# A change to a kernel

A Trainium2 kernel in raw Bass. Each change is traced through the code before it is run; then its result is given, and at the end why.

## The inputs

From the reference program:

~~~python
kernel_name = 'mk_gnn_ffn_d2_gnn_r32_7d6529'
~~~

The reference program's inputs, by name, type and shape:

~~~text
x: float32 [512, 512]
src: int32 [16384]
dst: int32 [16384]
edge_attr_16: float32 [16384, 16]
edge_weight: float32 [16384]
L0_gnn_Wq: float32 [512, 512]
L0_gnn_bq: float32 [512]
L0_gnn_Wk: float32 [512, 512]
L0_gnn_bk: float32 [512]
L0_gnn_Wv: float32 [512, 512]
L0_gnn_bv: float32 [512]
L0_gnn_Wo: float32 [512, 512]
L0_gnn_bo: float32 [512]
L0_gnn_We: float32 [16, 8]
L0_gnn_be: float32 [8]
L0_ffn_router_w: float32 [512, 8]
L0_ffn_router_b: float32 [8]
L0_ffn_gate_up_proj: float32 [8, 512, 2048]
L0_ffn_gate_up_proj_bias: float32 [8, 2048]
L0_ffn_down_proj: float32 [8, 1024, 512]
L0_ffn_down_proj_bias: float32 [8, 512]
L1_gnn_ln_gamma: float32 [512]
L1_gnn_ln_beta: float32 [512]
L1_gnn_cheb_W: float32 [5, 512, 512]
L1_gnn_cheb_b: float32 [512]
L1_gnn_lin_W: float32 [512, 512]
L1_gnn_lin_b: float32 [512]
L1_ffn_Wr: float32 [8, 512]
L1_ffn_br: float32 [8]
L1_ffn_W1: float32 [8, 512, 1024]
L1_ffn_b1: float32 [8, 1024]
L1_ffn_W2: float32 [8, 1024, 512]
L1_ffn_b2: float32 [8, 512]
~~~

## The kernel

This version passes the check below. Parts that the changes do not touch are left out, as marked.

~~~python
from contextlib import ExitStack
import concourse.bass as bass
from concourse import mybir
from concourse.alu_op_type import AluOpType as ALU
ACT = mybir.ActivationFunctionType
F32 = mybir.dt.float32
F16 = mybir.dt.float16
I32 = mybir.dt.int32
U32 = mybir.dt.uint32
AX_X = mybir.AxisListType.X
P = 128
X_SCALE = 16.0
W_SCALE = 256.0
XW_BACK = 1.0 / (X_SCALE * W_SCALE)
# ... lines 15 to 17 left out
B_SCALE = 64.0
LN_EPS = 1e-5
SHARE = 4096.0
class Chain:
    def __init__(self, eng, sem):
        self.eng, self.sem, self.base, self.k = eng, sem, 0, 0
    def add(self, ins):
        self.k += 1
        ins.then_inc(self.sem, 1)
    def link(self, ins):
        self.k += 1
        ins.then_inc(self.sem, 1)
        self.eng.wait_ge(self.sem, self.base + self.k)
def build_network(nc, a, out):
    N, D = a["x"].shape
# ... lines 33 to 39 stand in the diff
    GP = P // GN
    NE = a["router_b"].shape[0]
    J = a["chunks0"].shape[1]
    W = 64
    S = 160
    TAIL = S - P
    MORE = 2 * N // (S + 1)
    PASSES = NE + MORE
# ... lines 48 to 50 left out
    with ctx:
        def sb(name, shape, dt):
            return ctx.enter_context(nc.sbuf_tensor(name, shape, dt))
        def sem(name):
            return ctx.enter_context(nc.semaphore(name))
        KB = 256
        r_stage = sb("r_stage", [P, 24 * KB], F32)
        r_split = sb("r_split", [P, 48 * KB], F32)
        r_gnn = sb("r_gnn", [P, 48 * KB], F32)
        r_work = sb("r_work", [P, 28 * KB], F32)
        r_mid = sb("r_mid", [P, 16 * KB], F32)
        x_sb = sb("x_sb", [P, T, D], F32)
# ... lines 63 to 65 left out
        def view(region, start_kb, n, dt, pattern=None, **sizes):
            per = 2 if dt == F16 else 1
            ap = region[:, int(start_kb * KB):int(start_kb * KB) + n // per]
            if dt != F32:
                ap = ap.bitcast(dt)
            return ap.rearrange(pattern, **sizes) if pattern else ap
        xT_hi = view(r_xT, 0, K * N, F16, "p (k n) -> p k n", k=K)
        xT_lo = view(r_xT, 4, K * N, F16, "p (k n) -> p k n", k=K)
# ... lines 74 to 85 stand in the diff
        qkvo_hi = [view(r_gnn, 8 * m, K * D, F16, "p (k n) -> p k n", k=K) for m in range(4)]
        qkvo_lo = [view(r_gnn, 8 * m + 4, K * D, F16, "p (k n) -> p k n", k=K) for m in range(4)]
        v_sb = view(r_mid, 0, T * D, F32, "p (t d) -> p t d", t=T)
        score = view(r_mid, 8, T * P, F32, "p (t k h) -> p t k h", t=T, k=GN)
        iota_i = view(r_mid, 10, N, F32).bitcast(I32)
        eb_f = view(r_mid, 12, C * H, F32, "p (c h) -> p c h", h=H)
        dl_hot = view(r_gnn, 32, C * GN, F16, "p (c g) -> p c g", g=GN)
        eb_hi = view(r_gnn, 36, C * H, F16, "p (c h) -> p c h", h=H)
# ... lines 94 to 100 stand in the diff
        w_f = view(r_gnn, 47, C, F32)
        src_r = view(r_mid, 8, P, F32)
        dst_r = view(r_mid, 8.5, P, F32)
        rel_r = view(r_mid, 9, P, F32)
        GC = 4
# ... lines 106 to 141 left out
        bk_lo = view(r_work, 4, T * D, F16, "p (t d) -> p t d", t=T)
        xT_f = [view(r_work, 2 * k, N, F32) for k in range(K)]
        out_t = [view(r_work, 16 + 2 * t, D, F32) for t in range(T)]
        iota_n = sb("iota_n", [P, N], F16)
# ... lines 146 to 151 stand in the diff
        base_i = view(r_lap, 3, C, F32)[0:1, :].bitcast(I32)
        flag_f = sb("flag_f", [1, 2], F32)
        flag_i = sb("flag_i", [1, 1], I32)
        src_f = view(r_lap, 0, C, F32)
        dst_f = view(r_lap, 0.5, C, F32)
# ... lines 157 to 169 left out
        has = sb("has", [P, T], F32)
        ndinv = sb("ndinv", [P, T], F32)
        dinv = sb("dinv", [P, T], F32)
        cols = sb("cols", [P, 4, K], F32)
        rows = [view(r_mid, 0.5 * i, P, F32) for i in range(2)]
        cb_bc = sb("cb_bc", [P, D], F32)
        lb_bc = sb("lb_bc", [P, D], F32)
        rt_raw = [sb(f"rt_raw{f}", [P, K, NE], F32) for f in range(2)]
        rt_hi = [sb(f"rt_hi{f}", [P, K, NE], F16) for f in range(2)]
        rt_lo = [sb(f"rt_lo{f}", [P, K, NE], F16) for f in range(2)]
        rt_b = [sb(f"rt_b{f}", [P, NE], F32) for f in range(2)]
        cols_of = [2 * J + K, J + K]
        bias = [sb(f"bias{f}", [P, PASSES, cols_of[f]], F32) for f in range(2)]
        bias_sel = [view(r_work, 24, MORE * cols_of[f] * NE, F32, "p (i c e) -> p i c e", i=MORE, c=cols_of[f])
                    for f in range(2)]
        b_out = [view(r_mid, 1 + 2 * f, D, F32)[0:NE, :] for f in range(2)]
# ... lines 186 to 196 left out
        before_me = sb("before_me", [P, P], F16)
# ... lines 198 to 201 left out
        slot_id = sb("slot_id", [P, 2], F32)
# ... lines 203 to 222 left out
        list_f = sb("list_f", [1, 24], F32)
        list_i = [sb(f"list_i{f}", [1, 24], I32) for f in range(2)]
        x_dram = [nc.dram_tensor(f"x_dram{f}", [N + 1 + S, D], F32, kind="Internal").ap() for f in range(2)]
        pb = [ctx.enter_context(nc.psum_tensor(f"pb{i}", [P, 512], F32)) for i in range(8)]
        rows_psum = sem("rows_psum")
        rows_read = sem("rows_read")
        x_in = sem("x_in")
        edges_in = sem("edges_in")
        edge_rows = sem("edge_rows")
        edge_cols = sem("edge_cols")
        base_ready = sem("base_ready")
        attr_in = sem("attr_in")
        wraw_in = [sem(f"wraw_in{m}") for m in range(4)]
        small_in = sem("small_in")
        tables = sem("tables")
        iota_step = sem("iota_step")
        dch = sem("dve_chain")
        ach = sem("act_chain")
# ... lines 241 to 249 stand in the diff
        xlo_ready = sem("xlo_ready")
        qw_hi = sem("qw_hi")
        qw_lo = sem("qw_lo")
        qk_psum = sem("qk_psum")
        qk_ready = sem("qk_ready")
        v_psum = sem("v_psum")
        v_ready = sem("v_ready")
        score_psum = sem("score_psum")
        score_read = sem("score_read")
# ... lines 259 to 279 left out
        lapf_ready = sem("lapf_ready")
        laphi_ready = sem("laphi_ready")
        laplo_ready = sem("laplo_ready")
        rt_split = sem("rt_split")
        rt_split_lo = sem("rt_split_lo")
        rt_psum = sem("rt_psum")
        rt_logit = sem("rt_logit")
        rt_exp = sem("rt_exp")
# ... lines 288 to 293 stand in the diff
        xnhi_ready = sem("xnhi_ready")
        xnlo_ready = sem("xnlo_ready")
# ... lines 296 to 299 left out
        cheb_lo = sem("cheb_lo")
# ... lines 301 to 354 left out
        ex = [Expert(f) for f in range(2)]
        AHEAD = 4
        LAG = 3
        block = ctx.enter_context(nc.Block())
        def bc(ap, pos, n):
            shape = list(ap.shape)
            u = ap.unsqueeze(pos)
            shape.insert(pos, n)
            return u.to_broadcast(shape)
# ... lines 364 to 386 left out
        def _(sp):
            sp.dma_start(x_sb[:, :, :], a["x"].rearrange("(t p) d -> p t d", p=P)).then_inc(x_in, 16)
            for dst, name in ((src_i, "src"), (dst_i, "dst"), (w_f, "edge_weight")):
                sp.dma_start(dst, a[name].rearrange("(c p) -> c p", p=P)).then_inc(edges_in, 16)
            for m, name in enumerate(("Wq", "Wk", "Wv", "Wo")):
                sp.dma_start(w_raw[m].rearrange("p (k n) -> p k n", k=K),
# ... lines 393 to 400 stand in the diff
                    sp.wait_ge(x.whi, e * J + (c - 3))
                    sp.wait_ge(x.wlo, e * J + (c - 3))
                s = chunks[x.f].rearrange("e j p n -> p e j n")[:, bass.ds(w, 1), c:c + 1, :]
                sp.dma_start(x.stage(c), s.rearrange("p e j n -> p (e j n)")).then_inc(x.w_in[c % 4], 16)
            def load_matrix(m):
                sp.dma_start(cheb_raw[m], a["cheb_lin"][m].rearrange("(k p) n -> p k n", p=P)).then_inc(cheb_in[m], 16)
            def keep_x(f):
                rows = x_dram[f][1:N + 1, :].rearrange("(t p) d -> p t d", p=P)
                for t in range(T):
                    sp.dma_start(rows[:, t, :], x_sb[:, t, :]).then_inc(x_kept[f], 16)
                for s, n in enumerate((P, TAIL)):
                    o = N + 1 + s * P
                    sp.dma_start(x_dram[f][o:o + n, :], x_sb[0:n, 0, :]).then_inc(x_kept[f], 16)
# ... lines 414 to 463 left out
        def _(pool):
# ... lines 465 to 471 left out
            nc.gpsimd.affine_select(out=mask[:, :], in_=mask[:, :], compare_op=ALU.is_ge, fill=0.0,
                                    base=0, pattern=[[-GN, GP]], channel_multiplier=1).then_inc(iota_step, 1)
            pool.wait_ge(iota_step, 4)
            nc.gpsimd.affine_select(out=mask[:, :], in_=mask[:, :], compare_op=ALU.is_ge, fill=0.0,
                                    base=GN - 1, pattern=[[GN, GP]], channel_multiplier=-1).then_inc(tables, 1)
            nc.gpsimd.tensor_copy(iota_n[:, :], iota_i).then_inc(tables, 1)
# ... lines 478 to 483 left out
            nc.gpsimd.tensor_copy(slot_id[:, :], slot_i[:, :]).then_inc(tables, 1)
            def inv_sqrt(n):
                pool.wait_ge(var_ready, n + 1)
# ... lines 487 to 500 stand in the diff
            nc.gpsimd.iota(node_i[:, :], pattern=[[P, T]], base=1, channel_multiplier=1).then_inc(rank_step, 1)
# ... lines 502 to 551 left out
        def _(act):
# ... lines 553 to 561 left out
            for f, name in enumerate(("router_w", "WrT")):
                act.dma_start(rt_raw[f][:, :, :], a[name].rearrange("(k p) e -> p k e", p=P)).then_inc(small_in, 16)
            for f, name in enumerate(("down_bias", "b2")):
                act.dma_start(b_out[f], a[name]).then_inc(small_in, 16)
            def x_hi(n):
                for k in range(K):
                    act.wait_ge(xt_psum, K * n + k + 1)
                    nc.scalar.activation(xT_hi[:, k, :], pb[4 + k][:, :], ACT.Copy, scale=X_SCALE)\
                        .then_inc(xhi_ready, 1)
            def node_hi(f):
                act.wait_ge(xn_ready, T * (2 if f == 0 else 4))
                for t in range(T):
                    nc.scalar.activation(xn_hi[:, t, :], xn[:, t, :], ACT.Copy, scale=X_SCALE)\
                        .then_inc(xnhi_ready, 1)
            def weight_hi(x, e, c):
                act.wait_ge(x.w_in[c % 4], e * 32 + (c // 4 + 1) * 16)
# ... lines 578 to 598 stand in the diff
            def sources(i, b, free):
# ... lines 600 to 603 left out
                for c in range(AC):
                    one = bass.ds(i * (2 * GC) + (b * GC + c), 1)
                    nc.scalar.activation(src_off[:, c, :], iota_n[:, :], ACT.Abs, bias=src_neg[:, one])\
                        .then_inc(off_ready, 1)
                for c in range(AC):
                    act.wait_ge(off_ready, i * (2 * AC) + (b * AC + c + 1))
# ... lines 610 to 616 stand in the diff
                for b in range(2):
                    sources(i, b, True)
            act.wait_ge(scatter_psum, 1)
            act.wait_ge(score_psum, T)
# ... lines 621 to 624 left out
            nc.scalar.activation(score, score, ACT.Exp).then_inc(exp_ready, 1)
# ... lines 626 to 649 left out
            def act_hi(x, s, j, early):
# ... lines 651 to 653 left out
                nc.scalar.activation(ah_b[j % 4], ac_b[j % 2], ACT.Copy,
                                     scale=X_SCALE * XW_BACK if x.f == 0 else X_SCALE).then_inc(x.ahi, 1)
            def expert_step(x, e, j, par, first=False):
# ... lines 657 to 662 stand in the diff
                        act.wait_ge(x.act, s - 1)
                    nc.scalar.activation(gl_b[b], x.hid_bank(0, b), ACT.Gelu_apprx_sigmoid,
                                         bias=at_expert(bias[0], e, j), scale=XW_BACK).then_inc(x.gate, 1)
                else:
                    if not (first and j < 2):
                        act.wait_ge(x.alo, s - 1)
                    nc.scalar.activation(ac_b[b], x.hid_bank(0, b), ACT.Gelu, bias=at_expert(bias[1], e, j),
# ... lines 670 to 680 stand in the diff
                    weigh(x, e - 1)
            def turn_in(x, p):
                act.wait_ge(x.down, (p + 1) * J)
                for d in range(2):
                    nc.scalar.activation(yT[:, d, :], out_bank(d), ACT.Identity,
                                         bias=at_expert(bias[x.f], p, x.out_col + d), scale=XW_BACK / SHARE)\
# ... lines 687 to 693 left out
            def gathered_hi(x, e, par):
                for i in range(2):
                    act.wait_ge(x.xg_psum, e * 4 + (i + 1))
                    nc.scalar.activation(xg_hi[par][:, 2 * i:2 * i + 2, :],
                                         pb[4 + i][:, :].rearrange("p (k n) -> p k n", k=2)[:, :, 0:S],
                                         ACT.Copy).then_inc(x.xghi, 1)
            def experts(f):
# ... lines 701 to 711 left out
                    expert_step(x, NE - 1, j, 1)
# ... lines 713 to 718 stand in the diff
                turn_in(x, last)
                weigh(x, last)
                return last
            def cheb_part_hi(n):
                m = CHEB_ORDER[n]
                act.wait_ge(cheb_in[m], 16)
                if m in (2, 1):
                    act.wait_ge(cheb_lo, K * (4 - m))
                elif m == 0:
                    act.wait_ge(laplo_ready, T)
                elif m == K + 1:
                    act.wait_ge(cheb_lo, K * 4)
# ... lines 731 to 763 left out
        def _(dve):
# ... lines 765 to 785 left out
            def x_lo(n):
                for k in range(K):
                    dve.wait_ge(xhi_ready, K * n + k + 1)
                    V.scalar_tensor_tensor(xT_lo[:, k, :], pb[4 + k][:, :], X_SCALE, xT_hi[:, k, :], ALU.mult,
                                           ALU.subtract).then_inc(xlo_ready, 1)
            def node_lo(f):
                for t in range(T):
                    dve.wait_ge(xnhi_ready, T * f + t + 1)
                    V.scalar_tensor_tensor(xn_lo[:, t, :], xn[:, t, :], X_SCALE, xn_hi[:, t, :], ALU.mult,
                                           ALU.subtract).then_inc(xnlo_ready, 1)
            def weight_lo(x, e, c):
# ... lines 797 to 807 stand in the diff
            ch.link(V.tensor_reduce(span[:, 0:1], dst_r, AX_X, ALU.min))
# ... lines 809 to 824 stand in the diff
            V.tensor_copy(base_i[:, :], pb[1][0:1, 0:C])
# ... lines 826 to 831 stand in the diff
            V.tensor_copy(w_l16[:, :], w_lo[:, :])
# ... lines 833 to 894 stand in the diff
                at = bass.ds(i * (2 * GC) + b * GC, GC)
                if windowed:
                    V.tensor_tensor(rel_hot[b], bc(iota_n[:, 0:W], 1, GC), bc(rel_h[:, at], 2, W), ALU.is_equal)\
# ... lines 898 to 921 left out
            dve.wait_ge(score_psum, T)
# ... lines 923 to 926 left out
            with dve.Else():
# ... lines 928 to 934 stand in the diff
                        flat[:, 2 * i:2 * i + 2, :],
                        pb[4 + i][:, :].rearrange("p (t s q) -> p t s q", t=2, s=2)[:, :, s, :],
                        1.0 / EB_SCALE, flat[:, 2 * i:2 * i + 2, :], ALU.mult, ALU.add)
                    ch.link(ins)
            by_head = score.rearrange("p t k h -> p t h k")
            ch.link(V.tensor_reduce(hmax[:, :, :], by_head, AX_X, ALU.max))
            V.tensor_tensor(score, score, bc(hmax[:, :, :], 2, GN), ALU.subtract).then_inc(logits_ready, 1)
# ... lines 942 to 945 left out
            def spread(t):
                if t >= 2:
                    dve.wait_ge(probT_psum, t - 1)
                V.tensor_tensor(prob[t % 2], bc(score[:, t, :, :].rearrange("p k h -> p h k"), 2, GP),
                                bc(bc(mask[:, :], 1, H), 3, GN), ALU.mult).then_inc(prob_ready, 1)
# ... lines 951 to 955 left out
            def project(t):
                dve.wait_ge(proj_psum, t + 1)
                ins = V.scalar_tensor_tensor(x_sb[:, t, :], pb[2 + t % 2][:, :], XW_BACK, x_sb[:, t, :], ALU.mult,
                                             ALU.add)
                ins.then_inc(x1_ready, 1)
# ... lines 961 to 965 left out
            for t in range(T + 2):
                if t < T:
# ... lines 968 to 975 stand in the diff
            ch.link(V.tensor_tensor(dinv[:, :], dinv[:, :], has[:, :], ALU.mult))
            V.tensor_scalar(ndinv[:, :], dinv[:, :], -2.0 * LAP_SCALE, None, ALU.mult)
            for t in range(T):
                V.tensor_scalar(diag[:, t, :], ident[:, :], dinv[:, t:t + 1], None, ALU.mult).then_inc(diag_ready, 1)
# ... lines 980 to 1019 left out
            def find_more(f):
                counts = pb[2][:, 3 * T * NE:(3 * T + 1) * NE]
                for m in range(3):
                    ins = V.tensor_scalar(over[:, m, :], counts, float(S * (m + 1)), None, ALU.is_gt)
                    (ch.add if m < 2 else ch.link)(ins)
            def list_codes(f):
# ... lines 1026 to 1029 left out
                for m in range(3):
                    ins = V.tensor_scalar(step8[:, :, m], code[:, :], NE * (m + 1) - 0.5, None, ALU.is_gt)
                    (ch.add if m < 2 else ch.link)(ins)
                ch.link(V.tensor_reduce(depth[:, :], step8[:, :, :], AX_X, ALU.add))
            def list_experts(f):
                ch.add(V.tensor_scalar(base8[:, :], depth[:, :], float(S), float(S), ALU.mult, ALU.add))
                ch.add(V.tensor_scalar(list_f[:, 0:8], first8[0:1, :], 1.0, None, ALU.min))
                ch.link(V.scalar_tensor_tensor(xe[:, :], depth[:, :], -float(NE), code[:, :], ALU.mult, ALU.add))
                ch.add(V.tensor_reduce(list_f[:, 16:17], list_f[:, 0:8], AX_X, ALU.add))
# ... lines 1039 to 1045 stand in the diff
                ch.link(V.tensor_reduce(placep[:, :, NE:PASSES], xsel[:, :, :, :], AX_X, ALU.add))
                ch.link(V.tensor_tensor(placep[:, :, NE:PASSES], placep[:, :, NE:PASSES], bc(base8[:, 0:MORE], 1, T),
                                        ALU.subtract))
            def list_shares(f):
                ch.link(V.tensor_tensor(xsel[:, :, :, :], bc(comb[:, :, :], 2, MORE), bc(is_xe[:, :, :], 1, T),
                                        ALU.mult))
                ch.link(V.tensor_reduce(combp[:, :, NE:PASSES], xsel[:, :, :, :], AX_X, ALU.add))
                split_shares(NE, PASSES)
# ... lines 1054 to 1061 stand in the diff
                for t in range(T):
                    ins = V.tensor_scalar(to_slot[:, t, :], iota_n[:, 0:S], at_pass(placep, t, e), None,
                                          ALU.is_equal)
                ins.then_inc(x.slot_ready, 1)
# ... lines 1066 to 1098 left out
            def laplacian(t):
                dve.wait_ge(dinv_psum, T)
                V.scalar_tensor_tensor(lap_f[t], adj[:, t, :], ndinv[:, t:t + 1], pb[3][:, :], ALU.mult, ALU.mult)\
                    .then_inc(lapf_ready, 1)
# ... lines 1103 to 1107 left out
            def act_lo(x, s, j):
                dve.wait_ge(x.ahi, s + 1)
                V.scalar_tensor_tensor(al_b[j % 4], ac_b[j % 2], X_SCALE * XW_BACK if x.f == 0 else X_SCALE,
                                       ah_b[j % 4], ALU.mult, ALU.subtract).then_inc(x.alo, 1)
            def expert_step(x, e, j, par, first=False):
# ... lines 1113 to 1118 stand in the diff
                    dve.wait_ge(x.gate, s + 1)
                    V.scalar_tensor_tensor(ac_b[b], x.hid_bank(1, b), at_expert(bias[0], e, J + j), gl_b[b], ALU.add,
# ... lines 1121 to 1127 stand in the diff
                if j == 5:
                    to_slots(x, e + 2)
# ... lines 1130 to 1132 left out
            def experts(f):
# ... lines 1134 to 1139 left out
                for j in range(J):
                    if f == 0 and j < 2:
# ... lines 1142 to 1149 stand in the diff
                        expert_step(x, i * 2 + 1, j, 1)
                    for j in range(J):
# ... lines 1152 to 1157 stand in the diff
                further(dve, n, body)
                last = n + (NE - 1)
# ... lines 1160 to 1167 left out
            def cheb_part_lo(n):
                m = CHEB_ORDER[n]
                for k in range(K):
                    dve.wait_ge(cheb_hi, n * K + k + 1)
                    V.scalar_tensor_tensor(cheb_at(m, k, 1), cheb_raw[m][:, k, :], W_SCALE, cheb_at(m, k, 0), ALU.mult,
                                           ALU.subtract).then_inc(cheb_lo, 1)
# ... lines 1174 to 1234 left out
        def _(pe):
            MM = nc.tensor.matmul
# ... lines 1237 to 1247 left out
            def x_split(n):
                pe.wait_ge(xhi_ready, K * (n + 1))
# ... lines 1250 to 1275 stand in the diff
                    for k in range(K):
                        at = slice(c * P, (c + 1) * P)
# ... lines 1278 to 1283 stand in the diff
                pe.wait_ge(qk_ready, K + t + 1)
                at = slice(t * P, (t + 1) * P)
                for k in range(K):
                    last = mm3(pb[t][:, :], xT_hi[:, k, at], xT_lo[:, k, at], qkvo_hi[2][:, k, :],
# ... lines 1288 to 1301 stand in the diff
                pe.wait_ge(hot_act, i * (2 * AC) + (b + 1) * AC)
                for c in range(GC):
                    if windowed:
                        cols, n = bass.ds(firsts[b * GC + c], W), W
                    else:
                        cols, n = slice(0, N), N
# ... lines 1308 to 1315 left out
            def all_scatter(windowed):
                with pe.Fori(0, C // (2 * GC)) as i:
# ... lines 1318 to 1321 left out
                            max_val=N - W, skip_runtime_bounds_check_because="a minimum with N - W made them")[1]
# ... lines 1323 to 1329 stand in the diff
            with pe.If(narrow):
# ... lines 1331 to 1549 left out
def kernel(**inputs):
# ... lines 1551 to 1555 left out
    E, J, P = 8, 8, 128
    def into(w):
        return w.reshape(E, 4, P, J, P).transpose(0, 3, 2, 1, 4).reshape(E, J, P, 4 * P)
    gu, down = g["L0_ffn_gate_up_proj"], g["L0_ffn_down_proj"].reshape(E, J, P, 512)
    chunks0 = _np.concatenate([into(gu[:, :, :J * P]), into(gu[:, :, J * P:]), down], axis=3)
# ... lines 1561 to 1570 stand in the diff
        "gamma": g["L1_gnn_ln_gamma"], "beta": g["L1_gnn_ln_beta"],
        "cheb_lin": _np.concatenate([g["L1_gnn_cheb_W"].transpose(0, 2, 1), g["L1_gnn_lin_W"].T[None]]),
# ... lines 1573 to 1586 left out
~~~

## The check

Each version is built for the chip and then run in the instruction-level simulator with its race detector on. The run must end, and the outputs must be finite and agree with the reference within bounds. A version can fail by a data race, a semaphore race, a deadlock, NaN or inf, wrong values, a read of memory that it has not written, or a refusal by the build. The simulator fills memory that was never written with NaN and refuses most reads of bytes that still belong to an earlier tile.

## Change 1, to the kernel above

~~~diff
--- before.py
+++ after.py
@@ -33,7 +33,7 @@
     T = N // P
     K = D // P
     C = a["src"].shape[0] // P
-    H, ED = a["WeT"].shape
+    H = a["be"].shape[0]
     HD = D // H
     NG = 32
     GN = N // NG
@@ -74,12 +74,10 @@
         adj = view(r_split, 40, T * N, F32, "p (t n) -> p t n", t=T)
         lap_hi = view(r_lap, 0, T * N, F16, "p (t n) -> p t n", t=T)
         lap_lo = view(r_lap, 4, T * N, F16, "p (t n) -> p t n", t=T)
-        attr = view(r_work, 0, C * ED, F32, "p (c d) -> p c d", d=ED)
-        EC = 8
-        attr_w = [view(r_work, kb, EC * H * ED, F32, "p (c h d) -> p c h d", h=H, d=ED) for kb in (8, 12, 24, 16, 20)]
-        AB = len(attr_w)
+        EC = P // 16
+        attr = view(r_work, 0, C // EC * P, F32, "p (g e) -> p g e", e=P)
         xn = view(r_work, 16, T * D, F32, "p (t d) -> p t d", t=T)
-        score_m = [view(r_work, 4 * b, H * P, F32, "p (h j k) -> p h j k", h=H, j=GP) for b in range(2)]
+        score_m = [view(r_work, 8 + b, 2 * H * GN, F32, "p (t h k) -> p t h k", t=2, h=H) for b in range(2)]
         w_raw = [view(r_split, 8 * m, K * D, F32) for m in range(4)]
         qT = view(r_split, 32, K * N, F32, "p (k n) -> p k n", k=K)
         kT = view(r_split, 40, K * N, F32, "p (k n) -> p k n", k=K)
@@ -94,7 +92,7 @@
         eb_lo = view(r_gnn, 38, C * H, F16, "p (c h) -> p c h", h=H)
         bv_bc = view(r_gnn, 40, D, F32)
         bo_bc = view(r_gnn, 42, D, F32)
-        we_bc = view(r_gnn, 44, H * ED, F32, "p (h d) -> p h d", h=H)
+        we_b = view(r_gnn, 44, EC * H, F32)
         be_bc = view(r_gnn, 45, H, F32)
         src_i = view(r_gnn, 46, C, F32).bitcast(I32)
         dst_i = view(r_gnn, 46.5, C, F32).bitcast(I32)
@@ -146,6 +144,7 @@
         ident = sb("ident", [P, P], F32)
         ones = sb("ones", [P, P], F32)
         mask = sb("mask", [P, GP], F32)
+        mask2 = sb("mask2", [P, 2], F32)
         iota_e = sb("iota_e", [P, 8], F32)
         zeros = sb("zeros", [P, P], F16)
         span = sb("span", [C, 3], F32)
@@ -241,9 +240,7 @@
         var_ready = sem("var_ready")
         rstd_ready = sem("rstd_ready")
         xn_ready = sem("xn_ready")
-        attr_mul = sem("attr_mul")
-        eb_sum = sem("eb_sum")
-        edge_bias = sem("edge_bias")
+        eb_psum = sem("eb_psum")
         xt_psum = sem("xt_psum")
         xf_ready = sem("xf_ready")
         xhi_ready = sem("xhi_ready")
@@ -288,6 +285,7 @@
         comb_ready = sem("comb_ready")
         place_psum = sem("place_psum")
         list_ready = sem("list_ready")
+        more_ready = sem("more_ready")
         rank_step = sem("rank_step")
         x_kept = [sem(f"x_kept{f}") for f in range(2)]
         x_back = sem("x_back")
@@ -393,8 +391,7 @@
                              a[name].rearrange("(k p) n -> p k n", p=P)).then_inc(wraw_in[m], 16)
                 if m == 0:
                     sp.dma_start(attr, a["attr"]).then_inc(attr_in, 16)
-                    sp.dma_start(we_bc.rearrange("p h d -> p (h d)"),
-                                 a["WeT"].rearrange("h d -> (h d)").partition_broadcast(P)).then_inc(attr_in, 16)
+                    sp.dma_start(we_b, a["WeB"]).then_inc(attr_in, 16)
             chunks = [a["chunks0"], a["chunks1"]]
             def load_chunk(x, e, w, c):
                 if not (isinstance(e, int) and e == 0 and c < 4):
@@ -487,14 +484,6 @@
                 nc.gpsimd.tensor_tensor(rstd[:, :], var_eps[:, :], neg_half[:, :], ALU.pow).then_inc(rstd_ready, 1)
             pool.wait_ge(tables, 9)
             inv_sqrt(0)
-            pool.wait_ge(attr_in, 32)
-            for i in range(C // EC):
-                if i == 3:
-                    pool.wait_ge(xhi_ready, K)
-                if i >= AB:
-                    pool.wait_ge(eb_sum, i - AB + 1)
-                nc.gpsimd.tensor_tensor(attr_w[i % AB], bc(attr[:, EC * i:EC * (i + 1), :], 2, H), bc(we_bc, 1, EC),
-                                        ALU.mult).then_inc(attr_mul, 1)
             pool.wait_ge(deg_ready, 1)
             nc.gpsimd.tensor_tensor(dinv[:, :], deg[:, :], neg_half[:, :], ALU.pow).then_inc(dinv_pow, 1)
             nc.gpsimd.memset(aux[:, :, :, :], 0.0).then_inc(rank_step, 1)
@@ -578,21 +567,27 @@
                 if not (isinstance(e, int) and e == 0 and c < J):
                     act.wait_ge(x.down, e * J + (c - J + 1))
                 nc.scalar.activation(x.hi(c), x.stage(c), ACT.Copy, scale=W_SCALE).then_inc(x.whi, 1)
-            x_hi(0)
-            for m in range(4):
+            def qkvo_hi_part(m):
                 act.wait_ge(wraw_in[m], 16)
                 nc.scalar.activation(qkvo_hi[m], w_raw[m].rearrange("p (k n) -> p k n", k=K), ACT.Copy,
                                      scale=W_SCALE).then_inc(qw_hi, 1)
-            act.wait_ge(small_in, 16 * 15)
-            for f in range(2):
-                nc.scalar.activation(rt_hi[f][:, :, :], rt_raw[f][:, :, :], ACT.Copy, scale=W_SCALE)\
-                    .then_inc(rt_split, 1)
-            act.wait_ge(rows_read, 1)
-            for i in range(2 * K):
+            def qk_out(i):
                 act.wait_ge(qk_psum, i + 1)
                 dst, c = (qT, i) if i < K else (kT, i - K)
                 nc.scalar.activation(dst[:, c, :], pb[(4 + i) % 8][:, :], ACT.Identity, bias=cols[:, i // K, c:c + 1],
                                      scale=XW_BACK).then_inc(qk_ready, 1)
+            qkvo_hi_part(0)
+            x_hi(0)
+            for m in range(1, 4):
+                qkvo_hi_part(m)
+            act.wait_ge(rows_read, 1)
+            for i in range(K):
+                qk_out(i)
+            for f in range(2):
+                nc.scalar.activation(rt_hi[f][:, :, :], rt_raw[f][:, :, :], ACT.Copy, scale=W_SCALE)\
+                    .then_inc(rt_split, 1)
+            for i in range(K, 2 * K):
+                qk_out(i)
             act.wait_ge(qw_lo, 4)
             for c in range(AHEAD):
                 weight_hi(ex[0], 0, c)
@@ -610,7 +605,7 @@
                     nc.scalar.activation(src_hot[b][:, c, :], src_off[:, c, :], ACT.Relu, bias=ones[:, 0:1],
                                          scale=-1.0).then_inc(hot_act, 1)
             act.wait_ge(base_ready, 1)
-            act.wait_ge(edge_bias, 1)
+            act.wait_ge(eb_psum, 1)
             for b in range(2):
                 sources(0, b, False)
             with act.Fori(1, C // (2 * GC)) as i:
@@ -657,6 +652,11 @@
                 b, s = j % 2, e * J + j
                 if j == 3 and not first:
                     turn_in(x, e - 1)
+                if first and x.f == 0 and j == 2:
+                    act.wait_ge(lapf_ready, T)
+                if first and x.f == 1 and j == 0:
+                    act.wait_ge(cheb_lo, (K + 2) * K)
+                weight_hi(x, e, j + AHEAD)
                 act.wait_ge(x.hid_psum, s + 1)
                 if x.f == 0:
                     if not (first and j < 2):
@@ -670,11 +670,6 @@
                                          scale=XW_BACK).then_inc(x.act, 1)
                 if not (first and j == 0):
                     act_hi(x, s - 1, (j - 1) % J, first and j < 5)
-                if first and x.f == 0 and j == 2:
-                    act.wait_ge(lapf_ready, T)
-                if first and x.f == 1 and j == 0:
-                    act.wait_ge(cheb_lo, (K + 2) * K)
-                weight_hi(x, e, j + AHEAD)
                 if j == 4:
                     gathered_hi(x, e + 1, 1 - par)
                 if j == 6 and not first:
@@ -713,6 +708,7 @@
                 def body(e, par):
                     for j in range(J):
                         expert_step(x, e, j, par)
+                act.wait_ge(more_ready, f + 1)
                 further(act, n, body)
                 last = n + (NE - 1)
                 act_hi(x, last * J + (J - 1), J - 1, False)
@@ -797,11 +793,17 @@
                 dve.wait_ge(x.whi, e * J + (c + 1))
                 V.scalar_tensor_tensor(x.lo(c), x.stage(c), W_SCALE, x.hi(c), ALU.mult, ALU.subtract)\
                     .then_inc(x.wlo, 1)
+            def qkvo_lo_part(m):
+                dve.wait_ge(qw_hi, m + 1)
+                V.scalar_tensor_tensor(qkvo_lo[m].rearrange("p k n -> p (k n)"), w_raw[m], W_SCALE,
+                                       qkvo_hi[m].rearrange("p k n -> p (k n)"), ALU.mult, ALU.subtract)\
+                    .then_inc(qw_lo, 1)
             dve.wait_ge(x_in, 16)
             layernorm(0, xn)
+            qkvo_lo_part(0)
+            x_lo(0)
             dve.wait_ge(edges_in, 48)
             dve.wait_ge(tables, 9)
-            V.tensor_scalar(before_me[:, :], iota_n[:, 0:P], slot_id[:, 0:1], None, ALU.is_gt)
             V.tensor_copy(src_r, src_i)
             ch.link(V.tensor_copy(dst_r, dst_i))
             V.tensor_reduce(span[:, 1:2], dst_r, AX_X, ALU.max)
@@ -809,16 +811,27 @@
             ch.link(V.tensor_scalar(span[:, 0:1], span[:, 0:1], float(N - W), None, ALU.min))
             V.tensor_tensor(span[:, 2:3], span[:, 1:2], span[:, 0:1], ALU.subtract)
             V.tensor_scalar(rel_r, dst_r, span[:, 0:1], None, ALU.subtract).then_inc(edge_rows, 1)
-            x_lo(0)
-            def qkvo_lo_part(m):
-                dve.wait_ge(qw_hi, m + 1)
-                V.scalar_tensor_tensor(qkvo_lo[m].rearrange("p k n -> p (k n)"), w_raw[m], W_SCALE,
-                                       qkvo_hi[m].rearrange("p k n -> p (k n)"), ALU.mult, ALU.subtract)\
-                    .then_inc(qw_lo, 1)
-            qkvo_lo_part(0)
+            V.tensor_scalar(before_me[:, :], iota_n[:, 0:P], slot_id[:, 0:1], None, ALU.is_gt)
+            ch.link(V.tensor_reduce(mask2[:, :], mask[:, :].rearrange("p (j g) -> p g j", g=2), AX_X, ALU.add))
+            ch.link(V.tensor_scalar(mask2[:, :], mask2[:, :], float(HD) ** -0.5, None, ALU.mult))
+            dve.wait_ge(rows_psum, 2)
+            n0, n1 = 2 * NE * J, NE * J
+            V.tensor_copy(cols[:, 0:2, :], pb[2][:, n0 + n1:n0 + n1 + 2 * K].rearrange("p (v k) -> p v k", v=2))
+            V.tensor_scalar(cols[:, 2:4, :], pb[2][:, n0 + n1 + 2 * K:n0 + n1 + 4 * K]
+                            .rearrange("p (v k) -> p v k", v=2), X_SCALE, None, ALU.mult)
+            cols0 = pb[2][:, 0:n0].rearrange("p (e j) -> p e j", e=NE)
+            V.tensor_copy(bias[0][:, 0:NE, 0:J], cols0[:, :, 0:J])
+            V.tensor_scalar(bias[0][:, 0:NE, J:2 * J], cols0[:, :, J:2 * J], 1.0, 1.0 / XW_BACK, ALU.add, ALU.mult)
+            V.tensor_copy(bias[1][:, 0:NE, 0:J], pb[2][:, n0:n0 + n1].rearrange("p (e j) -> p e j", e=NE))
+            for f in range(2):
+                o = n0 + n1 + 4 * K + f * K * NE
+                ins = V.tensor_scalar(bias[f][:, 0:NE, cols_of[f] - K:cols_of[f]],
+                                      pb[2][:, o:o + K * NE].rearrange("p (d e) -> p e d", d=K), 1.0 / SHARE, None,
+                                      ALU.mult)
+            ins.then_inc(rows_read, 1)
             dve.wait_ge(edge_cols, 1)
             V.tensor_copy(src_f[:, :], pb[0][:, 0:C])
-            ch.link(V.tensor_copy(dst_f[:, :], pb[0][:, P:P + C]))
+            V.tensor_copy(dst_f[:, :], pb[0][:, P:P + C])
             V.tensor_copy(rel_h[:, :], pb[0][:, 2 * P:2 * P + C])
             V.tensor_scalar(src_neg[:, :], pb[0][:, 0:C], -1.0, None, ALU.mult)
             ch.link(V.tensor_scalar(w_lo[:, :], pb[0][:, 3 * P:3 * P + C], EDGE_SCALE, None, ALU.mult))
@@ -826,6 +839,7 @@
             ch.link(V.tensor_reduce(flag_f[:, 0:1], pb[1][0:1, P:P + C], AX_X, ALU.max))
             ch.link(V.tensor_scalar(flag_f[:, 1:2], flag_f[:, 0:1], float(W), None, ALU.is_lt))
             V.tensor_copy(flag_i[:, :], flag_f[:, 1:2]).then_inc(base_ready, 1)
+            qkvo_lo_part(1)
             ch.link(V.tensor_copy(w_h16[:, :], w_lo[:, :]))
             ch.link(V.tensor_copy(w_hi[:, :], w_h16[:, :]))
             ch.link(V.tensor_tensor(w_lo[:, :], w_lo[:, :], w_hi[:, :], ALU.subtract))
@@ -833,62 +847,37 @@
             ch.link(V.tensor_copy(dst_i, dst_f[:, :]))
             ch.link(V.tensor_scalar(dst_i, dst_i, GN - 1, None, ALU.bitwise_and))
             ch.link(V.tensor_copy(dl_h[:, :], dst_i))
+            qkvo_lo_part(2)
             ch.link(V.tensor_tensor(dl_hot, bc(iota_n[:, 0:GN], 1, C), bc(dl_h[:, :], 2, GN), ALU.is_equal))
-            qkvo_lo_part(1)
-            EARLY = 4
-            def edge_bias_sum(i):
-                dve.wait_ge(attr_mul, i + 1)
-                V.tensor_reduce(eb_f[:, EC * i:EC * (i + 1), :].rearrange("p c h -> p (c h)"),
-                                attr_w[i % AB].rearrange("p c h d -> p (c h) d"), AX_X, ALU.add).then_inc(eb_sum, 1)
-            for i in range(EARLY):
-                edge_bias_sum(i)
-            dve.wait_ge(small_in, 16 * 15)
-            dve.wait_ge(rows_psum, 2)
-            n0, n1 = 2 * NE * J, NE * J
-            cols0 = pb[2][:, 0:n0].rearrange("p (e j) -> p e j", e=NE)
-            V.tensor_copy(bias[0][:, 0:NE, 0:J], cols0[:, :, 0:J])
-            V.tensor_scalar(bias[0][:, 0:NE, J:2 * J], cols0[:, :, J:2 * J], 1.0, 1.0 / XW_BACK, ALU.add, ALU.mult)
-            V.tensor_copy(bias[1][:, 0:NE, 0:J], pb[2][:, n0:n0 + n1].rearrange("p (e j) -> p e j", e=NE))
+            qkvo_lo_part(3)
             for f in range(2):
-                o = n0 + n1 + 4 * K + f * K * NE
-                V.tensor_scalar(bias[f][:, 0:NE, cols_of[f] - K:cols_of[f]],
-                                pb[2][:, o:o + K * NE].rearrange("p (d e) -> p e d", d=K), 1.0 / SHARE, None, ALU.mult)
-            V.tensor_copy(cols[:, 0:2, :], pb[2][:, n0 + n1:n0 + n1 + 2 * K].rearrange("p (v k) -> p v k", v=2))
-            V.tensor_scalar(cols[:, 2:4, :], pb[2][:, n0 + n1 + 2 * K:n0 + n1 + 4 * K]
-                            .rearrange("p (v k) -> p v k", v=2), X_SCALE, None, ALU.mult).then_inc(rows_read, 1)
-            qkvo_lo_part(2)
-            for i in range(EARLY, C // EC):
-                if i == 6:
-                    ch.link(V.tensor_tensor(x_sb[:, :, :], x_sb[:, :, :], bc(bo_bc, 1, T), ALU.add))
-                if i == 8:
-                    qkvo_lo_part(3)
-                if i == 12:
-                    for f in range(2):
-                        dve.wait_ge(rt_split, f + 1)
-                        V.scalar_tensor_tensor(rt_lo[f][:, :, :].rearrange("p k e -> p (k e)"),
-                                               rt_raw[f][:, :, :].rearrange("p k e -> p (k e)"), W_SCALE,
-                                               rt_hi[f][:, :, :].rearrange("p k e -> p (k e)"), ALU.mult,
-                                               ALU.subtract).then_inc(rt_split_lo, 1)
-                edge_bias_sum(i)
-            dve.wait_ge(eb_sum, C // EC)
-            ch.link(V.tensor_tensor(eb_f, eb_f, bc(be_bc, 1, C), ALU.add))
+                dve.wait_ge(rt_split, f + 1)
+                V.scalar_tensor_tensor(rt_lo[f][:, :, :].rearrange("p k e -> p (k e)"),
+                                       rt_raw[f][:, :, :].rearrange("p k e -> p (k e)"), W_SCALE,
+                                       rt_hi[f][:, :, :].rearrange("p k e -> p (k e)"), ALU.mult,
+                                       ALU.subtract).then_inc(rt_split_lo, 1)
+            ch.link(V.tensor_tensor(x_sb[:, :, :], x_sb[:, :, :], bc(bo_bc, 1, T), ALU.add))
+            dve.wait_ge(eb_psum, 1)
+            half = C // 2
+            for i in range(2):
+                ins = V.tensor_tensor(eb_f[:, half * i:half * (i + 1), :],
+                                      pb[6 + i][:, :].rearrange("p (c h) -> p c h", h=H), bc(be_bc, 1, half), ALU.add)
+                (ch.add if i == 0 else ch.link)(ins)
             ch.link(V.tensor_scalar(eb_hi, eb_f, EB_SCALE, None, ALU.mult))
             ch.link(V.scalar_tensor_tensor(eb_lo, eb_f, EB_SCALE, eb_hi, ALU.mult, ALU.subtract))
             for t in range(T):
                 dve.wait_ge(v_psum, t + 1)
                 V.scalar_tensor_tensor(v_sb[:, t, :], pb[t][:, :], XW_BACK, bv_bc, ALU.mult, ALU.add)\
                     .then_inc(v_ready, 1)
-            for t in range(T):
-                dve.wait_ge(score_psum, t + 1)
-                for i in range(2):
-                    ins = V.tensor_tensor(score_m[t % 2][:, i:H:2, :, :],
-                                          pb[4 + 2 * (t % 2) + i][:, :].rearrange("p (h j k) -> p h j k", h=4, j=GP),
-                                          bc(bc(mask[:, :], 1, 4), 3, GN), ALU.mult)
-                    ins.then_inc(score_read, 1)
-                dve.wait_ge(score_read, 2 * t + 2)
-                ch.link(V.tensor_reduce(score[:, t, :, :].rearrange("p k h -> p h k"),
-                                        score_m[t % 2].rearrange("p h j k -> p h k j"), AX_X, ALU.add))
-            V.memset(flag_f[:, 0:1], 0.0).then_inc(edge_bias, 1)
+            for c in range(AHEAD):
+                weight_lo(ex[0], 0, c)
+            for i in range(2):
+                dve.wait_ge(score_psum, 2 * i + 2)
+                both = pb[4 + i][:, :].rearrange("p (t h g k) -> p t h g k", t=2, h=H, g=2)
+                ch.link(V.tensor_scalar(score_m[i], both[:, :, :, 1, :], mask2[:, 1:2], None, ALU.mult))
+                V.scalar_tensor_tensor(score[:, 2 * i:2 * i + 2, :, :].rearrange("p t k h -> p t h k"),
+                                       both[:, :, :, 0, :], mask2[:, 0:1], score_m[i], ALU.mult, ALU.add)\
+                    .then_inc(score_read, 1)
             def one_hots(i, b, free, windowed):
                 if free:
                     dve.wait_ge(hot_used, i * 2 + (b - 1))
@@ -928,7 +917,6 @@
                 all_one_hots(False)
             dve.wait_ge(scatter_psum, 1)
             flat = score.rearrange("p t k h -> p t (k h)")
-            ch.link(V.tensor_scalar(score, score, float(HD) ** -0.5, None, ALU.mult))
             for s in range(2):
                 for i in range(2):
                     ins = V.scalar_tensor_tensor(
@@ -968,8 +956,6 @@
                     spread(t)
                 if 1 <= t <= T:
                     head_lo(t - 1)
-                if t < AHEAD:
-                    weight_lo(ex[0], 0, t)
                 if t >= 2:
                     project(t - 2)
             dve.wait_ge(dinv_pow, 1)
@@ -1039,7 +1025,7 @@
                 ch.add(V.tensor_copy(list_f[:, 8:16], xe[0:1, :]))
                 ch.link(V.tensor_tensor(is_xe[:, :, :], bc(iota_e[:, 0:NE], 1, MORE), bc(xe[:, 0:MORE], 2, NE),
                                         ALU.is_equal))
-                ch.link(V.tensor_copy(list_i[f][:, 0:17], list_f[:, 0:17]))
+                V.tensor_copy(list_i[f][:, 0:17], list_f[:, 0:17]).then_inc(list_ready, 1)
             def list_places(f):
                 ch.link(V.tensor_tensor(xsel[:, :, :, :], bc(placep[:, :, 0:NE], 2, MORE), bc(is_xe[:, :, :], 1, T),
                                         ALU.mult))
@@ -1054,8 +1040,8 @@
             def list_biases(f):
                 ch.link(V.tensor_tensor(bias_sel[f], bc(bias[f][:, 0:NE, :].rearrange("p e c -> p c e"), 1, MORE),
                                         bc(is_xe[:, :, :], 2, cols_of[f]), ALU.mult))
-                V.tensor_reduce(bias[f][:, NE:PASSES, :], bias_sel[f], AX_X, ALU.add).then_inc(list_ready, 1)
-                dve.wait_ge(list_ready, f + 1)
+                V.tensor_reduce(bias[f][:, NE:PASSES, :], bias_sel[f], AX_X, ALU.add).then_inc(more_ready, 1)
+                dve.wait_ge(more_ready, f + 1)
             def to_slots(x, e):
                 if not (isinstance(e, int) and e == 0):
                     dve.wait_ge(x.slots_psum, e)
@@ -1113,6 +1099,7 @@
                 b, s = j % 2, e * J + j
                 if j == 3 and not first:
                     turn_in(x, e - 1)
+                weight_lo(x, e, j + AHEAD)
                 if x.f == 0:
                     if not (first and j < 2):
                         dve.wait_ge(x.alo, s - 1)
@@ -1121,7 +1108,6 @@
                                            ALU.mult).then_inc(x.act, 1)
                 if not (first and j == 0):
                     act_lo(x, s - 1, (j - 1) % J)
-                weight_lo(x, e, j + AHEAD)
                 if j == 4:
                     gathered_lo(x, e + 1, 1 - par)
                     slots_of(x, e + 1)
@@ -1142,8 +1128,8 @@
                         laplacian(2 * j)
                         laplacian(2 * j + 1)
                     expert_step(x, 0, j, 0, True)
-                    if 2 <= j < 7:
-                        (list_codes, list_experts, list_places, list_shares, list_biases)[j - 2](f)
+                    if 2 <= j < 6:
+                        (list_codes, list_experts, list_places, list_shares)[j - 2](f)
                 n = count_more(f, dve)
                 with dve.Fori(0, NE // 2 - 1) as i:
                     for j in range(J):
@@ -1152,6 +1138,8 @@
                         expert_step(x, i * 2 + 2, j, 0)
                 for j in range(J):
                     expert_step(x, NE - 1, j, 1)
+                    if j == 0:
+                        list_biases(f)
                 def body(e, par):
                     for j in range(J):
                         expert_step(x, e, j, par)
@@ -1250,26 +1238,28 @@
                 pe.wait_ge(xlo_ready, K * (n + 1))
             pe.wait_ge(tables, 9)
             transpose_x(0)
-            pe.wait_ge(edge_rows, 1)
-            for n, r in enumerate((src_r, dst_r, rel_r, w_f)):
-                nc.tensor.transpose(pb[0][:, n * P:n * P + C], r, ident[:, :])
-            nc.tensor.transpose(pb[1][0:1, 0:C], span[:, 0:1], ident[:, :])
-            nc.tensor.transpose(pb[1][0:1, P:P + C], span[:, 2:3], ident[:, :]).then_inc(edge_cols, 1)
+            def edges_turn():
+                pe.wait_ge(edge_rows, 1)
+                for n, r in enumerate((src_r, dst_r, rel_r, w_f)):
+                    nc.tensor.transpose(pb[0][:, n * P:n * P + C], r, ident[:, :])
+                nc.tensor.transpose(pb[1][0:1, 0:C], span[:, 0:1], ident[:, :])
+                nc.tensor.transpose(pb[1][0:1, P:P + C], span[:, 2:3], ident[:, :]).then_inc(edge_cols, 1)
+            def rows_turn():
+                pe.wait_ge(small_in, 16 * 15)
+                nr = NE * J + 4 * K
+                nc.tensor.transpose(pb[2][:, 0:P], rows[0][:, :], ident[:, :]).then_inc(rows_psum, 1)
+                nc.tensor.transpose(pb[2][:, P:P + nr], rows[1][0:nr, :], ident[0:nr, 0:nr])
+                for f in range(2):
+                    for d in range(K):
+                        o = P + nr + (f * K + d) * NE
+                        last = nc.tensor.transpose(pb[2][:, o:o + NE], b_out[f][:, d * P:(d + 1) * P],
+                                                   ident[0:NE, 0:NE])
+                last.then_inc(rows_psum, 1)
             x_split(0)
             for m in range(2):
                 pe.wait_ge(qw_hi, m + 1)
                 pe.wait_ge(qw_lo, m + 1)
                 if m == 1:
-                    pe.wait_ge(small_in, 16 * 15)
-                    nr = NE * J + 4 * K
-                    nc.tensor.transpose(pb[2][:, 0:P], rows[0][:, :], ident[:, :]).then_inc(rows_psum, 1)
-                    nc.tensor.transpose(pb[2][:, P:P + nr], rows[1][0:nr, :], ident[0:nr, 0:nr])
-                    for f in range(2):
-                        for d in range(K):
-                            o = P + nr + (f * K + d) * NE
-                            last = nc.tensor.transpose(pb[2][:, o:o + NE], b_out[f][:, d * P:(d + 1) * P],
-                                                       ident[0:NE, 0:NE])
-                    last.then_inc(rows_psum, 1)
                     pe.wait_ge(rows_read, 1)
                     pe.wait_ge(base_ready, 1)
                 for c in range(K):
@@ -1278,6 +1268,15 @@
                         last = mm3(pb[4 * (1 - m) + c][:, :], qkvo_hi[m][:, k, at], qkvo_lo[m][:, k, at],
                                    xT_hi[:, k, :], xT_lo[:, k, :], k == 0, k == K - 1)
                     last.then_inc(qk_psum, 1)
+                    if m == 0 and c == 1:
+                        rows_turn()
+                        edges_turn()
+            pe.wait_ge(attr_in, 32)
+            pe.wait_ge(qk_ready, K)
+            for g in range(C // EC):
+                last = MM(pb[6 + g // 8][:, (g % 8) * EC * H:(g % 8 + 1) * EC * H], attr[:, g, :], we_b,
+                          start=True, stop=True)
+            last.then_inc(eb_psum, 1)
             pe.wait_ge(qw_hi, 3)
             pe.wait_ge(qw_lo, 3)
             for t in range(T):
@@ -1288,14 +1287,14 @@
                                qkvo_lo[2][:, k, :], k == 0, k == K - 1)
                 last.then_inc(v_psum, 1)
             pe.wait_ge(qk_ready, 2 * K)
+            Q = 2 * GN
             for t in range(T):
-                if t >= 2:
-                    pe.wait_ge(score_read, 2 * (t - 1))
-                at = slice(t * P, (t + 1) * P)
-                for h in range(H):
-                    r = slice(HD * (h % 2), HD * (h % 2) + HD)
-                    o = pb[4 + 2 * (t % 2) + h % 2][:, (h // 2) * P:(h // 2 + 1) * P]
-                    last = MM(o, qT[r, h // 2, at], kT[r, h // 2, at], start=True, stop=True)
+                for i in range(P // Q):
+                    at = slice(t * P + Q * i, t * P + Q * (i + 1))
+                    for h in range(H):
+                        r = slice(HD * (h % 2), HD * (h % 2) + HD)
+                        o = pb[4 + t // 2][Q * i:Q * (i + 1), (t % 2) * H * Q + Q * h:(t % 2) * H * Q + Q * (h + 1)]
+                        last = MM(o, qT[r, h // 2, at], kT[r, h // 2, at], start=True, stop=True)
                 last.then_inc(score_psum, 1)
             def scatter(i, b, windowed, firsts):
                 pe.wait_ge(hot_ready, i * 2 + (b + 1))
@@ -1323,7 +1322,7 @@
                     for b in range(2):
                         scatter(i, b, windowed, firsts)
             pe.wait_ge(v_ready, T)
-            pe.wait_ge(score_read, 2 * T)
+            pe.wait_ge(score_read, 2)
             for t in range(T + 2):
                 MM(pb[t][:, :], zeros[:, :], iota_n[:, :], start=True, stop=False, skip_group_check=True)
             narrow = pe.value_load(flag_i[0:1, 0:1], min_val=0, max_val=1)
@@ -1561,10 +1560,11 @@
     chunks1 = _np.concatenate([into(g["L1_ffn_W1"]), g["L1_ffn_W2"].reshape(E, J, P, 512)], axis=3)
     laid = {
         "x": g["x"], "src": g["src"], "dst": g["dst"], "edge_weight": g["edge_weight"],
-        "attr": g["edge_attr_16"].reshape(-1, 128, 16).transpose(1, 0, 2),
+        "attr": g["edge_attr_16"].reshape(-1, 8, 128, 16).transpose(1, 3, 0, 2).reshape(128, -1, 128),
+        "WeB": _np.kron(_np.eye(8, dtype=_np.float32), g["L0_gnn_We"]),
         "Wq": g["L0_gnn_Wq"], "bq": g["L0_gnn_bq"], "Wk": g["L0_gnn_Wk"], "bk": g["L0_gnn_bk"],
         "Wv": g["L0_gnn_Wv"], "bv": g["L0_gnn_bv"], "Wo": g["L0_gnn_Wo"], "bo": g["L0_gnn_bo"],
-        "WeT": g["L0_gnn_We"].T, "be": g["L0_gnn_be"],
+        "be": g["L0_gnn_be"],
         "router_w": g["L0_ffn_router_w"], "router_b": g["L0_ffn_router_b"],
         "gate_up_bias": g["L0_ffn_gate_up_proj_bias"], "down_bias": g["L0_ffn_down_proj_bias"],
         "chunks0": chunks0, "chunks1": chunks1,
~~~

### Trace

1. The diff in order.
- Shapes: `ED` goes; `H` comes from `be`.
- `attr` becomes `[p, g, e]` at `r_work` 0 KB, `score_m` moves to 8 and 9 KB, and `attr_w` goes.
- `we_bc` becomes `we_b` (64 fp32 at `r_gnn` 44 KB); `mask2` is added.
- Semaphores: `attr_mul`, `eb_sum` and `edge_bias` go; `eb_psum` and `more_ready` come.
- SP loads `WeB`. Pool loses the attribute products.
- ACT: Q/K/V/O splits, `qk_out` and the router split are reordered; `sources` is gated by `eb_psum`; `weight_hi` moves up; `more_ready` is waited on.
- DVE: row and edge work is reordered, edge bias is read from `pb[6]` and `pb[7]`, scores come from `pb[4]` and `pb[5]`, `weight_lo` is earlier, and `list_biases` moves to pass `NE - 1`.
- PE: `rows_turn` and `edges_turn` go inside the Q product; bias matmuls are added; scores are computed in 32-node blocks.
- Host: `attr` and `WeB` layouts.

2. Sizes. x is [512, 512], so T = K = 4, with H = 8, HD = 64, GN = 16, GP = 8. The old `i == 12` branch and the bank widths fit C = 128. `attr` holds 16·128 fp32 = 8 KB, bytes 0 to 8 KB of `r_work`. `score_m` holds 2·8·16 fp32 = 1 KB each, at 8 to 10 KB. `xn` starts at 16 KB. `we_b` takes 256 bytes before `be_bc` at 45. These views are disjoint.

3. Edge bias values. The host puts edge `(g*8+c)*128+p`, feature d, at partition `16c+d`, row g, column p. `WeB` is block diagonal, so `MM(..., attr[:, g, :], we_b)` gives `[p, 8c+h]`. Columns `(g % 8) * 64` fill 512 in bank `6 + g // 8`. DVE reads 64 chunks of 8 heads per bank, which matches. Each product is one start/stop matmul, so clearing a bank's written-bits loses no sum. `pe.wait_ge(qk_ready, K)` shows ACT has emptied banks 4 to 7, and `attr_in` 32 covers both loads.

4. Does the start deadlock? ACT runs part 0, `x_hi(0)` and parts 1 to 3, none of which waits for rows. DVE runs `qkvo_lo_part(0)`, `x_lo(0)`, then raises `edge_rows` before waiting for `rows_psum` 2. PE passes `x_split(0)`, makes Q columns 0 and 1, then `rows_turn` (needs `small_in` 240) and `edges_turn` (`edge_rows` already issued). DVE raises `rows_read`, reads `pb[0]` and `pb[1]`, raises `base_ready`, then does part 1. PE with m = 1 needs exactly `qw_lo` 2, `rows_read` 1 and `base_ready` 1. No cycle closes.

5. The removed ACT wait on `small_in`: does `rt_hi` read loaded bytes? ACT waits `rows_read`, raised by DVE after `rows_psum` 2, raised by PE after `small_in` 240. The order is transitive. `cols` is written before the instruction carrying `rows_read`, on the same DVE queue, so `qk_out` reads it written.

6. Banks 0 to 3. The m = 1 matmuls overwrite `pb[0]` to `pb[3]` after `rows_read` and `base_ready`; every DVE read of those banks precedes the respective increment. V in `pb[t]` waits `qk_ready` K+t+1. This closes.

7. `mask2` values. Summing `mask` over j in `(j g)` gives 1 where the parity of `p // 16` is g, scaled by 1/8. `both` decodes columns as t, h, g, k, with bank column `(t%2)*256+32h+16g+k`. Adding both masked halves selects each node's own group. The old `HD ** -0.5` multiply is removed, so scaling happens once.

8. Score synchronisation between engines. t = 0 and 1 go to `pb[4]`, t = 2 and 3 to `pb[5]`. DVE waits `score_psum` 2 then 4, so it never reads the bank being filled. PE waits `score_read` 2 before zeroing banks 4 and 5. DVE and PE are kept apart.

9. Are the score matmuls kept apart from each other? For t = 0, i = 0, h = 0, `r` is partitions 0 to 63 and `o` is `pb[4][0:32, 0:32]`. For h = 1, `r` is 64 to 127 and `o` is `pb[4][0:32, 32:64]`. These have different row tiles, the same column tile, and the same bank and quadrant. The old line chose `pb[4 + 2 * (t % 2) + h % 2]`, so even and odd heads had separate banks; the new `pb[4 + t // 2]` has no `h % 2`. The Trainium skill's PSUM page states that different row tiles cannot access one bank at the same time, that software must synchronise them, and that such writes into one bank × quadrant raise the collision error at four or more fp32 columns.

10. Does anything separate them? The loop over h contains only `MM`; the only semaphore action is `last.then_inc(score_psum, 1)` after the whole t. The tensor engine page says MATMULs complete in program order, but it also shows different row tiles overlapping, starting about 4 ns apart. Completion order does not prevent simultaneous writes. Each matmul has 32 columns. A middle case, t = 2, i = 3, h = 4 and 5, writes `pb[5][96:128, 128:160]` and `[96:128, 160:192]` from rows 0 to 63 and 64 to 127: the same pattern. At the end, h = 6 and 7 of t = 3 repeat it. Disjoint columns do not help, because the collision is by bank × quadrant. This suspicion stays open.

11. ACT gate. `sources` now starts after `eb_psum`, possibly while DVE still uses `score_m` at 8 to 10 KB. The placement of `src_off` and `src_hot` is left out, so no verdict rests here.

12. Expert reorder. At j = 2 ACT waits `lapf_ready` 4, which DVE issues at j = 0 and 1, before any need of ACT's j = 2. At j = 4 `weight_hi` waits `down` `e*J+1`, which needs the activation of step 0; at j = 7 it needs the one of step 3. With `LAG = 3` these precede the current step. DVE's `weight_lo` waits the `whi` that ACT issues earlier in its own step. No cycle appears in the printed lines.

13. Lists. `list_i` signals `list_ready`; the extra biases signal `more_ready`, on which ACT waits `f + 1` before `further` and DVE waits in `list_biases`. The body of `count_more` is left out. Semaphore totals fall by one.

14. Weighing. Layout, masks, bank hand-offs and start order close. The remaining fault is step 9: adjacent score matmuls from row tiles 0 and 64 share a bank × quadrant with no ordering, on every schedule and in the first score block. The forecast is a PSUM bank conflict at these matmuls. The main doubt is whether the detector models row tiles of one engine.

Verdict before the run: it fails with a data race (chance of passing: 46 in 100).

### Result

The version was refused by the build.

~~~text
AssertionError: scalar_tensor_tensor: out lowers to [[4096, 128], [128, 2], [1, 8], [8, 16]], which has 3 free dimensions of more than one element; the compiler back end takes at most two besides the partition dimension (contiguous dimensions merge: slice or rearrange the operand so that they do, or issue one scalar_tensor_tensor per outer index) (the compiler back end: "ScalarTensorTensor instruction requires 2D or 3D inputs")
  line 1584, in kernel: build_network(nc, aps, out)
  line 759, in build_network: @block.vector
  line 878, in _: V.scalar_tensor_tensor(score[:, 2 * i:2 * i + 2, :, :].rearrange("p t k h -> p t h k"),
~~~

## Trying a fix

The message refuses the output of the `scalar_tensor_tensor` that the change wrote into the score loop. `score` is stored as t, k, h, so `.rearrange("p t k h -> p t h k")` over two t gives [128, 2], [1, 8], [8, 16]: t, h and k. No neighbouring pair merges: a t step would have to be 8 and an h step 128. That is three free dimensions where two are allowed. The `tensor_scalar` before it was not refused, and its PSUM operand does merge, 256 = 8 · 32. A repair has to issue one instruction per t, leaving h and k. Putting `score` into head-major order would instead touch most of its later readers. `score_read` must keep rising once per i, after both t, because PE waits for 2.

~~~diff
--- before.py
+++ after.py
@@ -876,7 +876,9 @@
                 both = pb[4 + i][:, :].rearrange("p (t h g k) -> p t h g k", t=2, h=H, g=2)
                 ch.link(V.tensor_scalar(score_m[i], both[:, :, :, 1, :], mask2[:, 1:2], None, ALU.mult))
-                V.scalar_tensor_tensor(score[:, 2 * i:2 * i + 2, :, :].rearrange("p t k h -> p t h k"),
-                                       both[:, :, :, 0, :], mask2[:, 0:1], score_m[i], ALU.mult, ALU.add)\
-                    .then_inc(score_read, 1)
+                for t in range(2):
+                    ins = V.scalar_tensor_tensor(score[:, 2 * i + t, :, :].rearrange("p k h -> p h k"),
+                                                 both[:, t, :, 0, :], mask2[:, 0:1], score_m[i][:, t, :, :],
+                                                 ALU.mult, ALU.add)
+                ins.then_inc(score_read, 1)
             def one_hots(i, b, free, windowed):
                 if free:
~~~

Each output is now [1, 8], [8, 16], the PSUM input is h by k, and the `score_m` slice is contiguous, so the refusal goes. The second instruction of each i carries the increment on the same queue, so the total stays 2 and PE's wait still covers both. The refusal may have hidden the bank conflict of step 9, since even and odd heads still share a bank and quadrant, or a conflict from the earlier `weight_lo`, whose target view is not printed. Chance of passing: 50 in 100.

The patched version failed with a data race.

~~~text
PsumBankConflict: PSUM bank conflict (core 0): PE WRITE(pb4) and the earlier PE WRITE(pb4) both use PSUM bank 4, partitions 0-31, and nothing orders them: the earlier instruction is PE instruction #193 and engine PE is only synchronized with PE instructions through #128. PSUM collision: two Tensor Engine matmuls from different row tiles (stationary operands at SBUF partitions 0 and 64, tiling mode 64x32) write the same PSUM bank quadrant (partitions 0-31 and 0-31) without ordering. The PE array runs different row tiles of one tiling mode concurrently; on trn2 this is NRT error 1004 (PSUM_COLLISION) at 4 or more fp32 columns per matmul and silently wrong sums at 1-2 columns. Order the two with a semaphore wait, or put them on different banks. (neuron-cc's scheduler fences such pairs, in a pass concourse does not run; Tile serializes the accesses to each PSUM bank.)
[cut]
~~~

### A second try, on top of the first

The first refusal is gone, and the fault of step 9, which it hid, now shows. Both PE WRITE(pb4) in the message are score matmuls: `r` starts at partition 0 for even heads and 64 for odd ones, each writes 32 columns, and `pb[4 + t // 2]` gives neighbouring heads one bank and quadrant. PE instruction #193 is the earlier write; PE is synchronized only through #128. The change set this off by dropping `h % 2` from the bank. A repair has to part the row tiles. Head parity can choose the bank: T · 4 heads · 32 columns = 512, exactly one bank, without waits between heads. DVE must then wait for `score_psum` T, as every t writes both banks, and decode four t by four heads.

~~~diff
--- before.py
+++ after.py
@@ -78,5 +78,6 @@
         attr = view(r_work, 0, C // EC * P, F32, "p (g e) -> p g e", e=P)
         xn = view(r_work, 16, T * D, F32, "p (t d) -> p t d", t=T)
-        score_m = [view(r_work, 8 + b, 2 * H * GN, F32, "p (t h k) -> p t h k", t=2, h=H) for b in range(2)]
+        score_m = [view(r_work, 8 + b, T * (H // 2) * GN, F32, "p (t h k) -> p t h k", t=T, h=H // 2)
+                   for b in range(2)]
         w_raw = [view(r_split, 8 * m, K * D, F32) for m in range(4)]
         qT = view(r_split, 32, K * N, F32, "p (k n) -> p k n", k=K)
@@ -873,9 +874,9 @@
                 weight_lo(ex[0], 0, c)
             for i in range(2):
-                dve.wait_ge(score_psum, 2 * i + 2)
-                both = pb[4 + i][:, :].rearrange("p (t h g k) -> p t h g k", t=2, h=H, g=2)
+                dve.wait_ge(score_psum, T)
+                both = pb[4 + i][:, :].rearrange("p (t h g k) -> p t h g k", t=T, h=H // 2, g=2)
                 ch.link(V.tensor_scalar(score_m[i], both[:, :, :, 1, :], mask2[:, 1:2], None, ALU.mult))
-                for t in range(2):
-                    ins = V.scalar_tensor_tensor(score[:, 2 * i + t, :, :].rearrange("p k h -> p h k"),
+                for t in range(T):
+                    ins = V.scalar_tensor_tensor(score[:, t, :, i:H:2].rearrange("p k h -> p h k"),
                                                  both[:, t, :, 0, :], mask2[:, 0:1], score_m[i][:, t, :, :],
                                                  ALU.mult, ALU.add)
@@ -1296,5 +1297,6 @@
                     for h in range(H):
                         r = slice(HD * (h % 2), HD * (h % 2) + HD)
-                        o = pb[4 + t // 2][Q * i:Q * (i + 1), (t % 2) * H * Q + Q * h:(t % 2) * H * Q + Q * (h + 1)]
+                        at_o = Q * (t * (H // 2) + h // 2)
+                        o = pb[4 + h % 2][Q * i:Q * (i + 1), at_o:at_o + Q]
                         last = MM(o, qT[r, h // 2, at], kT[r, h // 2, at], start=True, stop=True)
                 last.then_inc(score_psum, 1)
~~~

Row tile 0 now writes only bank 4 and row tile 64 only bank 5, so no two of them meet. `score_m` keeps 1 KB per view, t and h still merge (128 = 4 · 32), and each output keeps two free dimensions. `score_read` still ends at 2 before PE zeroes the banks. What stays open is a further hidden fault, likely in the views not printed: `src_off`, or the targets of the earlier `weight_lo`. Chance of passing: 66 in 100.

The patched version passed the check.

The run confirms that the two patches together pass the check; the patched version was not run on a chip. The last patch cures the bank conflict by parting the row tiles, with no waits between heads. It gives up one overlap: DVE now waits for `score_psum` T, where it could start on the first bank after two t. No further hidden fault showed in this check. The first try's cut per t was a choice and not the only repair: one instruction per head would also leave at most two free dimensions in each operand.

## Why change 1 failed

The rule that decides the refusal comes from the message: a `scalar_tensor_tensor` takes at most two free dimensions of more than one element after contiguous ones merge. Before the change, `tensor_tensor` made the mask product and `tensor_reduce` the sum, one t at a time, so the rule did not arise.

The second fault has its own rule, in the second message: matmuls from different row tiles of one tiling mode that write one bank quadrant need an order or different banks. The old `h % 2` in the bank index had kept them apart.

On a chip. The build refuses this version, so no program exists and nothing reaches a chip.

The trace in hindsight. Step 7's values hold, but neither it nor any other step lowered the operands of the new instruction, so the trace never asked whether the build takes them. The limit of two free dimensions stands in the message, while the view of `score` that breaks it is printed.

Steps 9 and 10 found a real second fault: once the refusal was gone, the run reported the bank conflict they describe, which also settles step 14's doubt about the detector. Step 14 still called it the one remaining fault, although a build refusal precedes any simulated access, so the verdict of a data race named the wrong kind of failure for this version. Step 8's wait of 2 matched its two increments; the patched version keeps that count. Step 4's "exactly" is false in one point that changes nothing: PE with m = 1 also waits for `qw_hi` 2, which `qw_lo` 2 already implies.

To carry over. When a change puts `scalar_tensor_tensor` on a multi-dimensional view, write each operand as step and count pairs, merge what is contiguous, and check that at most two free dimensions of more than one element remain.
